# A change to a kernel

A Trainium2 kernel in raw Bass. Each change is traced through the code before it is run; then its result is given, and at the end why.

## The inputs

From the reference program:

~~~python
kernel_name = 'mk_vit_tower_d1_tok_img512_r4_12ab9f'
~~~

The reference program's inputs, by name, type and shape:

~~~text
x: float32 [64, 3, 224, 224]
L0_tok_W: float32 [128, 2352]
L0_tok_b: float32 [128]
L0_tok_class_token: float32 [1, 128]
L0_tok_pos_embed: float32 [65, 128]
L0_attn_Wqkv: float32 [4, 384, 128]
L0_attn_bqkv: float32 [4, 384]
L0_attn_W1: float32 [4, 512, 128]
L0_attn_b1: float32 [4, 512]
L0_attn_W2: float32 [4, 128, 512]
L0_attn_b2: float32 [4, 128]
L0_attn_g1: float32 [4, 128]
L0_attn_bt1: float32 [4, 128]
L0_attn_g2: float32 [4, 128]
L0_attn_bt2: float32 [4, 128]
L0_attn_g3: float32 [4, 128]
L0_attn_bt3: float32 [4, 128]
L0_ffn_gate_weight: float32 [128, 16]
L0_ffn_w1: float32 [16, 128, 128]
L0_ffn_b1: float32 [16, 128]
L0_ffn_w2: float32 [16, 128, 128]
L0_ffn_b2: float32 [16, 128]
~~~

## The kernel

This version passes the check below. Parts that the changes do not touch are left out, as marked.

~~~python
from contextlib import ExitStack
from typing import NamedTuple
import numpy as np
import concourse.bass as bass
from concourse import mybir
F32 = mybir.dt.float32
U32 = mybir.dt.uint32
ALU = mybir.AluOpType
ACT = mybir.ActivationFunctionType
X = mybir.AxisListType.X
B = 64
PATCHES = 64
SEQ = PATCHES + 1
D = 128
IN_D = 2352
MAIN = IN_D // D
REST = IN_D - MAIN * D
LAYERS, HEADS, HD, FF = 4, 8, 16, 512
EXPERTS, SLOTS, DFF = 16, 8, 128
EPS = 1e-5
HALVES = 2
IMG = 8
ITERS = B // (HALVES * IMG)
TILES = 4
SLOTN = TILES + 1
# ... lines 26 to 28 left out
UNITS = LAYERS * HALVES
PAIRS = TILES * HALVES
BLOCKS = MAIN + 1
SBANKS = 2
ACT_HEADS = 5
# ... lines 34 to 40 stand in the diff
VEC = {n: i for i, n in enumerate(("bq", "bk", "g1", "bt1", "g2", "bt2", "g3", "bt3", "b1_0", "b1_1", "b1_2", "b1_3"))}
NVEC = len(VEC)
ROW = {n: i for i, n in enumerate(("g1", "bt1", "g2", "bt2", "g3", "bt3"))}
NROW = len(ROW)
def shape_constants():
    c = np.zeros((D, CONST_W), np.float32)
    def put(name, a):
        at, n = CONST[name]
        a = np.asarray(a, np.float32)
        c[:a.shape[0], at:at + n] = a.reshape(a.shape[0], n)
# ... lines 51 to 60 left out
    one = np.zeros((D, SLOTN, IMG))
    for t in range(TILES):
        one[p, t, 2 * t + p // PATCHES] = 1
    one[np.arange(IMG), TILES, np.arange(IMG)] = 1
    put("onehot", one)
    put("headmask", p[:, None] // HD == np.arange(HEADS)[None, :])
    put("hsum", p[:, None] // HEADS == np.arange(IMG)[None, :])
    img = p // EXPERTS
# ... lines 69 to 108 stand in the diff
        return []
    return {
        "init": ["T0", "T1"],
        "proj": ["q0", "q1", "k0", "k1"],
        "cls1": ["score"], "cls2": ["heads"], "cls3": ["turn"],
        "mix2": ["turn", "turnc"], "mix3": ["mix0", "mix1", "mixc"],
        "norm2": ["T0", "T1"],
        "ffn0": ["h0", "h1", "h2", "h3"],
# ... lines 117 to 130 stand in the diff
            place[(it, seg, h, l, job)] = (b, count[b])
            n += 1
    return place
PLACE = psum_places()
class Signal:
    def __init__(self, sem, per, units, early=0):
        self.sem, self.per, self.units, self.early = sem, per, units, early
    def at(self, it, unit, k=None):
        return (it * self.units + unit) * self.per + (self.per if k is None else k) + self.early
# ... lines 140 to 145 left out
def vit_kernel(nc, x_main, x_rest, wp_main, wp_rest, cls0, pos, const, wqk, w1, w2, lvec, rows, gate, ew1, ew2, evec, out):
    ctx = ExitStack()
    with ctx:
        def sb(name, shape, dt=F32):
            return ctx.enter_context(nc.sbuf_tensor(name, shape, dt))
# ... lines 151 to 154 left out
        def signal(name, per=1, units=UNITS, early=0):
            return Signal(ctx.enter_context(nc.semaphore(name)), per, units, early)
        S = [ctx.enter_context(nc.psum_tensor(f"S{i}", [D, 2, 512], F32)) for i in range(SBANKS)]
# ... lines 158 to 166 left out
        vec = sb("vec", [D, LAYERS, NVEC])
        row = sb("row", [D, LAYERS, NROW, D])
        bq4 = sb("bq4", [D, LAYERS])
# ... lines 170 to 175 left out
        h0n = [both(f"h0n_{i}_", [D, SLOTN, D]) for i in range(2)]
# ... lines 177 to 192 left out
        r1 = both("r1", [D, SLOTN, D])
        nn = both("nn", [D, SLOTN, D])
# ... lines 195 to 203 left out
        mx = [sb(f"mx{i}", [D, HEADS]) for i in range(XB)]
        sm = [sb(f"sm{i}", [D, HEADS]) for i in range(XB)]
        aff = sb("aff", [D, SLOTN, EXPERTS])
        mxg = sb("mxg", [D, SLOTN])
        smg = sb("smg", [D, SLOTN])
        affT = sb("affT", [D, SEQ])
        gv = sb("gv", [D, SLOTS])
        gi = sb("gi", [D, SLOTS], U32)
# ... lines 212 to 219 stand in the diff
            return cst[:, at:at + n]
        ident = c_("ident")
        onehot = c_("onehot").rearrange("p (s i) -> p s i", s=SLOTN)
        HALF_E = EXPERTS // 2
        XIN = SLOTS * D
# ... lines 225 to 235 stand in the diff
        set_cls = signal("set_cls")
        set_dve = signal("set_dve")
        set_pool = signal("set_pool")
        filled = [signal(f"filled{b}") for b in range(RING)]
        drained = [signal(f"drained{b}") for b in range(RING)]
# ... lines 241 to 260 left out
        ln_mv = signal("ln_mv", 2, 1)
        ln_ve = signal("ln_ve", 2, 1)
        ln_rs = signal("ln_rs", 2, 1)
# ... lines 264 to 266 left out
        z_mid = signal("z_mid")
        z_in = signal("z_in")
        r3_in = signal("r3_in")
# ... lines 270 to 281 stand in the diff
        def jobs(it, seg, h, l, *names):
            return [job(it, seg, h, l, name) for name in names]
        def unit(h, l):
            return l * HALVES + h
        def nat(j):
            return range(0, 2) if j == 0 else range(2, SLOTN)
        def cols(j):
# ... lines 289 to 301 stand in the diff
                sp.dma_start(pixr[i][0:REST, :], x_rest[it * PAIRS + n]).then_inc(pix_in[i].sem, 16)
            sp.wait_ge(set_pool.sem, 2)
            load(0, 0)
            load(0, 1)
            for dst, src in ((cst[:], const), (vec[:], lvec), (big[0:IMG, 0:D], cls0.broadcast_to([IMG, D])),
                             (big[0:IMG, D:2 * D], pos[0:1, :].broadcast_to([IMG, D])),
                             (big[:, 4 * D:8 * D].rearrange("p (l d) -> p l d", l=LAYERS),
                              rows[:, :, NROW].broadcast_to([D, LAYERS, D])),
# ... lines 310 to 312 left out
                sp.dma_start(dst, src).then_inc(w_in.sem, 16)
            def reload(it, n):
                sp.wait_ge(patch_sum.sem, patch_sum.at(it, n - 2))
                load(it, n)
            def iteration(it, more):
                if more:
                    for n in range(PAIRS):
# ... lines 320 to 326 stand in the diff
                                     nn[h][PATCHES * a:PATCHES * (a + 1), 0:TILES, :]).then_inc(out_done[h].sem, 16)
                    sp.dma_start(o[:, :, 0, :], nn[h][0:IMG, TILES, :]).then_inc(out_done[h].sem, 16)
            for n in range(2, PAIRS):
                reload(0, n)
            for it in range(ITERS):
                iteration(it, it + 1 < ITERS)
            for h in range(HALVES):
                sp.wait_ge(out_done[h].sem, out_done[h].at(ITERS - 1, 0))
        @block.gpsimd
        def _(pool):
            for i in range(2):
                pool.memset(pixr[i][:], 1.0).then_inc(set_pool.sem, 1)
# ... lines 339 to 348 stand in the diff
                    pool.wait_ge(ln_ve.sem, ln_ve.at(u, 0, j + 1))
                    pool.tensor_tensor(r, r, c_("pow")[:, 0:len(s)], ALU.pow).then_inc(ln_rs.sem, 1)
            def row_(l, name):
                return row[:, l, ROW[name]:ROW[name] + 1, :].broadcast_to([D, SLOTN, D])
            def probabilities(it, n, t):
                g = (n * TILES + t) % XB
                pool.wait_ge(p_rec.sem, p_rec.at(it, n, t + 1))
                pool.tensor_tensor(P[g][:], P[g][:], sm[g][:].unsqueeze(2).broadcast_to([D, HEADS, SEQ]),
                                   ALU.mult).then_inc(p_mul.sem, 1)
# ... lines 358 to 364 stand in the diff
                        pool.wait_ge(R.drained, R.nth)
                    pool.tensor_tensor(qx[h][:].rearrange("p (i c) -> p i c", i=IMG)[:, :, 0:HEADS],
                                       qT[h][:, CHUNK * 2:TOK].unsqueeze(2).broadcast_to([D, IMG, HEADS]),
                                       c_("headmask").unsqueeze(1).broadcast_to([D, IMG, HEADS]),
                                       ALU.mult).then_inc(qx_in.sem, 1)
                elif seg == "keys":
                    for R in jobs(it, "proj", h, l, "k0", "k1"):
# ... lines 372 to 384 left out
                elif seg == "ffn0":
                    pool.wait_ge(ln_in.sem, ln_in.at(in_order[(it, "norm2", h, l)], 0))
                    pool.tensor_tensor(nn[h][:], zn[h][:], row_(l, "g2"), ALU.mult).then_inc(z_mid.sem, 1)
                    pool.wait_ge(z_mid.sem, z_mid.at(it, n))
                    pool.tensor_tensor(nn[h][:], nn[h][:], row_(l, "bt2"), ALU.add).then_inc(z_in.sem, 1)
                elif seg == "norm3":
                    pool.wait_ge(ln_in.sem, ln_in.at(in_order[(it, seg, h, l)], 0))
                    pool.tensor_tensor(xn[h][:, :, 0:D], nn[h][:], row_(l, "g3"), ALU.mult).then_inc(x_mid.sem, 1)
# ... lines 393 to 396 left out
        def _(act):
            def evacuate(it, seg, h, l, what, dst, bias=None, scale=1.0):
                J = job(it, seg, h, l, what)
                act.wait_ge(J.filled, J.nth)
                ps = J.bank
                src = ps[:, 0:dst.shape[-1]]
                if bias is None:
                    i = act.copy(dst, src)
                else:
                    i = act.activation(dst, src, ACT.Identity, bias=bias, scale=scale)
                i.then_inc(J.drained, 1)
            def v_(l, name):
                return vec[:, l, VEC[name]:VEC[name] + 1]
# ... lines 410 to 416 stand in the diff
                        evacuate(it, seg, h, l, f"T{j}", xT[h][:, cols(j)])
                elif seg == "proj":
                    for j in range(2):
                        evacuate(it, seg, h, l, f"q{j}", qT[h][:, cols(j)], bq4[:, l:l + 1], 0.25)
# ... lines 421 to 487 left out
                elif seg == "moe2":
                    for j in range(2):
                        evacuate(it, seg, h, l, f"T{j}", zT[h][:, cols(j)])
                elif seg == "moe3":
                    for R in jobs(it, "moe2", h, l, "gate"):
                        act.wait_ge(R.drained, R.nth)
                    act.activation(aff[:], aff[:], ACT.Exp).then_inc(moe_act.sem, 1)
                    J = job(it, seg, h, l, "aff")
                    act.wait_ge(J.filled, J.nth)
# ... lines 497 to 517 stand in the diff
                        for R in jobs(it, seg, h, l, f"up{u}"):
                            act.wait_ge(R.drained, R.nth)
                        v = hid[h][:, HALF_E * u:HALF_E * (u + 1), :]
# ... lines 521 to 546 stand in the diff
                    ready(j)
                    for s in nat(j):
                        ins = dve.bn_stats(st[h][:, s, :], source[:, s, 0:D])
                    ins.then_inc(ln_st.sem, 1)
                for j in range(2):
                    dve.wait_ge(ln_st.sem, ln_st.at(u, 0, j + 1))
                    for s in nat(j):
                        ins = dve.bn_aggr(mv[h][:, s, :], st[h][:, s, :])
# ... lines 555 to 561 stand in the diff
                    ins.then_inc(ln_in.sem, 1)
            def row_(l, name):
                return row[:, l, ROW[name], :]
            def sums(it, n, t):
                g = (n * TILES + t) % XB
                dve.wait_ge(p_exp.sem, p_exp.at(it, n, t + 1))
                dve.tensor_reduce(sm[g][:], P[g][:], X, ALU.add).then_inc(p_sum.sem, 1)
                dve.wait_ge(p_sum.sem, p_sum.at(it, n, t + 1))
                dve.reciprocal(sm[g][:], sm[g][:]).then_inc(p_rec.sem, 1)
            def heads(it, n, h, t):
# ... lines 572 to 585 stand in the diff
                    statistics(it, seg, h, l, h0n[it % 2][h], ready)
                    normalise(it, seg, h, l, "init", h0n[it % 2][h], xn[h])
                elif seg[:4] == "soft":
# ... lines 589 to 596 left out
                    dve.tensor_tensor(P[g][:].rearrange("p (b h) k -> p b h k", b=2), s4,
                                      mx[g][:].rearrange("p (b h) -> p b h", b=2).unsqueeze(3)
                                      .broadcast_to([D, 2, 4, SEQ]), ALU.subtract).then_inc(s_sub.sem, 1)
# ... lines 600 to 611 left out
                elif seg == "cls2":
# ... lines 613 to 616 left out
                    dve.tensor_scalar(Pc[h][:], Pc[h][:], sc[h][0:C, 3:4], None, ALU.mult).then_inc(cls_dve.sem, 1)
# ... lines 618 to 620 left out
                    dve.scalar_tensor_tensor(Vc[h][:, 0, :], ps[0:IMG, 0:SEQ], 0.0, c_("negc")[0:IMG, :],
                                             ALU.not_equal, ALU.mult).then_inc(cls_dve.sem, 1)
# ... lines 623 to 629 left out
                elif seg == "cls3":
# ... lines 631 to 635 left out
                    dve.tensor_scalar(LC[h][0:IMG, TILES, :], ident[0:IMG, 0:IMG], Ec[h][:, D:D + 1], None,
                                      ALU.mult).then_inc(cls_dve.sem, 1)
# ... lines 638 to 643 left out
                elif seg == "mix1":
# ... lines 645 to 648 left out
                    dve.scalar_tensor_tensor(U8[h][:], A8[h][:], 0.0,
                                             c_("neg").unsqueeze(1).broadcast_to([D, TILES, SEQ]),
                                             ALU.not_equal, ALU.mult).then_inc(u_in.sem, 1)
                    dve.tensor_tensor(A8[h][:], A8[h][:], c_("pos8").unsqueeze(1).broadcast_to([D, TILES, SEQ]),
                                      ALU.add).then_inc(u_in.sem, 1)
                    dve.wait_ge(u_in.sem, u_in.at(it, n, 2))
                    dve.tensor_tensor(U8[h][:], U8[h][:], A8[h][:], ALU.add).then_inc(u_in.sem, 1)
# ... lines 656 to 659 left out
                elif seg == "mix3":
# ... lines 661 to 676 left out
                    dve.scalar_tensor_tensor(r1[h][0:IMG, TILES, :], ps[0:IMG, 0:D], sc[h][0:IMG, 5:6],
                                             xn[h][0:IMG, TILES, 0:D], ALU.mult, ALU.add
                                             ).then_inc(J.drained, 1)
                elif seg == "norm1":
                    def ready(j):
                        for R in jobs(it, "mix3", h, l, *((f"mix{j}",) if j == 0 else ("mix1", "mixc"))):
# ... lines 683 to 697 stand in the diff
                                                           row_(l, "bt1"), ALU.mult, ALU.add)
                        ins.then_inc(y_in.sem, 1)
                    def ready(j):
                        dve.wait_ge(y_in.sem, y_in.at(it, n, j + 1))
                    statistics(it, seg, h, l, nn[h], ready)
                elif seg == "norm2":
                    normalise(it, seg, h, l, "norm1b", nn[h], zn[h])
                elif seg == "out":
                    dve.wait_ge(z_in.sem, z_in.at(it, n))
                    for j in range(2):
# ... lines 708 to 710 left out
                        if j == 1:
                            dve.tensor_tensor(r1[h][0:IMG, TILES, :], ps[0:IMG, 2 * D:3 * D],
                                              nn[h][0:IMG, TILES, :], ALU.add).then_inc(r3_in.sem, 1)
                        dve.tensor_tensor(r1[h][:, 2 * j:2 * j + 2, :],
                                          ps[:, 0:2 * D].rearrange("p (t d) -> p t d", t=2),
                                          nn[h][:, 2 * j:2 * j + 2, :], ALU.add).then_inc(J.drained, 1)
# ... lines 717 to 724 left out
                elif seg == "moe1":
                    dve.wait_ge(x_in.sem, x_in.at(it, unit(h, LAYERS - 1)))
                    dve.tensor_tensor(r1[h][:], h0n[it % 2][h][:], xn[h][:, :, 0:D], ALU.add).then_inc(r0_in.sem, 1)
# ... lines 728 to 730 left out
                elif seg == "moe2":
# ... lines 732 to 736 left out
                    dve.tensor_reduce(mxg[:], g3, X, ALU.max).then_inc(moe_dve.sem, 1)
                    dve.wait_ge(moe_dve.sem, moe_dve.at(it, h, 1))
                    dve.tensor_tensor(aff[:], g3, mxg[:].unsqueeze(2).broadcast_to([D, SLOTN, EXPERTS]),
                                      ALU.subtract).then_inc(J.drained, 1)
                elif seg == "moe3":
                    dve.wait_ge(moe_act.sem, moe_act.at(it, h, 1))
                    dve.tensor_reduce(smg[:], aff[:], X, ALU.add).then_inc(moe_dve.sem, 1)
                    dve.wait_ge(moe_dve.sem, moe_dve.at(it, h, 2))
                    dve.reciprocal(smg[:], smg[:]).then_inc(moe_dve.sem, 1)
                    dve.wait_ge(moe_dve.sem, moe_dve.at(it, h, 3))
                    dve.tensor_tensor(aff[:], aff[:], smg[:].unsqueeze(2).broadcast_to([D, SLOTN, EXPERTS]),
                                      ALU.mult).then_inc(moe_dve.sem, 1)
                    dve.wait_ge(moe_dve.sem, moe_dve.at(it, h, 4))
                    dve.tensor_tensor(AX, aff[:].unsqueeze(2).broadcast_to([D, SLOTN, IMG, EXPERTS]),
                                      onehot.unsqueeze(3).broadcast_to([D, SLOTN, IMG, EXPERTS]), ALU.mult
                                      ).then_inc(moe_dve.sem, 1)
                elif seg == "moe4":
                    for R in jobs(it, "moe3", h, l, "aff"):
# ... lines 755 to 764 stand in the diff
                    dve.tensor_tensor(OH[:], gf[:].unsqueeze(2).broadcast_to([D, SLOTS, D]),
# ... lines 766 to 777 stand in the diff
                    for u in range(2):
                        e = slice(HALF_E * u, HALF_E * (u + 1))
                        J = job(it, seg, h, l, f"{name}{u}")
                        dve.wait_ge(J.filled, J.nth)
                        ps = J.bank
                        dve.tensor_tensor(dst[:, e, :, :], ps[:, :].rearrange("p (e i s) -> p e i s", i=IMG, s=SLOTS),
# ... lines 784 to 795 stand in the diff
                    dve.tensor_tensor(nn[h][0:IMG, TILES, :], ps[0:IMG, 0:D], r1[h][0:IMG, TILES, :], ALU.add
                                      ).then_inc(J.drained, 1)
        @block.tensor
        def _(pe):
            mm = pe.matmul
            def patch(it, h, t, part):
                i = t % 2
                if part == 0:
                    pe.wait_ge(pix_in[i].sem, pix_in[i].at(it, (h * TILES + t) // 2))
                    if it + h + t > 0:
                        pe.wait_ge(patch_out.sem, patch_out.at(it, h * TILES + t - 1))
                for k in range(PIECE * part, min(PIECE * (part + 1), BLOCKS)):
                    if k < MAIN:
                        mm(pp[:, 0:D], pix[i][:, k, :], wpm[:, k, :], start=(k == 0), stop=False)
                    else:
                        mm(pp[:, 0:D], pixr[i][:], wpr[:], start=False, stop=True).then_inc(patch_sum.sem, 1)
            def to_T(it, seg, h, l, src):
                for j in range(2):
                    pe.wait_ge(ln_in.sem, ln_in.at(in_order[(it, seg, h, l)], 0, j + 1))
                    J = job(it, seg, h, l, f"T{j}")
                    pe.wait_ge(J.drained, J.before)
                    ps = J.bank
                    for i, s in enumerate(nat(j)):
                        if s < TILES:
                            ins = pe.transpose(ps[:, D * i:D * (i + 1)], src[:, s, 0:D], ident)
# ... lines 821 to 834 stand in the diff
                        for j in range(2):
                            if k == 0:
                                for R in jobs(it, *(("init", h, 0) if l == 0 else ("norm3", h, l - 1)), f"T{j}"):
                                    pe.wait_ge(R.drained, R.nth)
                            J = job(it, seg, h, l, f"{what}{j}")
                            pe.wait_ge(J.drained, J.before)
                            ps = J.bank
                            mm(ps[:, 0:width(j)], wq[:, l, k, :], xT[h][:, cols(j)], start=True, stop=True
# ... lines 843 to 860 left out
                elif seg == "cls1":
                    pe.wait_ge(qx_in.sem, qx_in.at(it, n))
                    J = job(it, seg, h, l, "score")
                    pe.wait_ge(J.drained, J.before)
# ... lines 865 to 870 left out
                elif seg == "cls2":
                    pe.wait_ge(cls_dve.sem, cls_dve.at(it, n, 4))
                    J = job(it, seg, h, l, "heads")
                    pe.wait_ge(J.drained, J.before)
# ... lines 875 to 877 left out
                elif seg == "cls3":
                    pe.wait_ge(cls_act.sem, cls_act.at(it, n))
                    J = job(it, seg, h, l, "turn")
                    pe.wait_ge(J.drained, J.before)
# ... lines 882 to 884 left out
                elif seg == "mix2":
                    pe.wait_ge(ec_in.sem, ec_in.at(it, n))
                    J = job(it, seg, h, l, "turn")
                    pe.wait_ge(J.drained, J.before)
# ... lines 889 to 893 left out
                    pe.wait_ge(J.drained, J.before)
# ... lines 895 to 898 left out
                elif seg == "mix3":
                    for R in jobs(it, "mix2", h, l, "turn", "turnc"):
                        pe.wait_ge(R.drained, R.nth)
                    if l > 0:
                        pe.wait_ge(x_in.sem, x_in.at(it, n - HALVES))
                    for j in range(2):
                        J = job(it, seg, h, l, f"mix{j}")
                        pe.wait_ge(J.drained, J.before)
# ... lines 907 to 914 left out
                    pe.wait_ge(J.drained, J.before)
# ... lines 916 to 925 left out
                elif seg[:3] == "ffn":
# ... lines 927 to 929 left out
                    for f in range(FF // D):
                        J = job(it, seg, h, l, f"h{f}")
                        pe.wait_ge(J.drained, J.before)
# ... lines 933 to 935 left out
                elif seg == "out":
                    for j in range(2):
# ... lines 938 to 940 left out
                        pe.wait_ge(J.drained, J.before)
# ... lines 942 to 950 left out
                elif seg == "moe2":
# ... lines 952 to 955 left out
                    pe.wait_ge(J.drained, J.before)
# ... lines 957 to 961 left out
                elif seg == "moe3":
                    pe.wait_ge(moe_dve.sem, moe_dve.at(it, h, 5))
                    J = job(it, seg, h, l, "aff")
                    pe.wait_ge(J.drained, J.before)
                    ps = J.bank
                    mm(ps[:, 0:1], AX[:, TILES].rearrange("p i e -> p (i e)"), xn[h][:, 0, D:D + 1], start=True,
                       stop=True)
                    for t in range(TILES):
                        ins = mm(ps[:, 1:SEQ], AX[:, t].rearrange("p i e -> p (i e)"), c_("stackI"), start=(t == 0),
# ... lines 971 to 977 stand in the diff
                        ps = J.bank
                        for k in range(4):
                            ins = pe.transpose(ps[:, D * k:D * (k + 1)], OH[:, 4 * u + k, :], ident)
                        ins.then_inc(J.filled, 1)
                    for u in range(2):
                        J = job(it, seg, h, l, f"ohc{u}")
                        pe.wait_ge(J.drained, J.before)
                        ps = J.bank
                        for k in range(4):
                            ins = pe.transpose(ps[0:IMG, D * k:D * (k + 1)], OHc[:, 4 * u + k, :], ident)
                        ins.then_inc(J.filled, 1)
# ... lines 989 to 1001 stand in the diff
                        pe.wait_ge(R.drained, R.nth)
                    for u in range(2):
                        J = job(it, seg, h, l, f"up{u}")
                        pe.wait_ge(J.drained, J.before)
                        ps = J.bank
                        for k in range(HALF_E):
                            e = HALF_E * u + k
                            ins = mm(ps[:, PATCHES * k:PATCHES * (k + 1)], ew1s[:, e, :],
                                     xin[h][:, e].rearrange("p i s -> p (i s)"), start=True, stop=True)
                        ins.then_inc(J.filled, 1)
                elif seg == "moe7":
                    for u in range(2):
                        pe.wait_ge(moe_act.sem, moe_act.at(it, h, 2 + u))
                        J = job(it, seg, h, l, f"down{u}")
                        pe.wait_ge(J.drained, J.before)
# ... lines 1017 to 1022 left out
                elif seg == "moe8":
                    for R in jobs(it, "moe7", h, l, "down0", "down1"):
                        pe.wait_ge(R.drained, R.nth)
                    for u in range(2):
                        J = job(it, seg, h, l, f"yT{u}")
                        pe.wait_ge(J.drained, J.before)
                        ps = J.bank
                        for k in range(4):
                            ins = pe.transpose(ps[:, D * k:D * (k + 1)], eo[:, 4 * u + k, :], ident)
                        ins.then_inc(J.filled, 1)
# ... lines 1033 to 1054 stand in the diff
    from concourse.bass_utils import run_bass_kernel_spmd as _run
    a = {k: np.asarray(v) for k, v in inputs.items()}
    pairs = B // 2
# ... lines 1058 to 1060 left out
    vecs = [a[L + "bqkv"][:, 0:D], a[L + "bqkv"][:, D:2 * D], a[L + "g1"], a[L + "bt1"], a[L + "g2"], a[L + "bt2"],
# ... lines 1062 to 1082 left out
    args = [nc.dram_tensor(k, v.shape, mybir.dt.from_np(v.dtype), kind="ExternalInput").ap() for k, v in arrays.items()]
    args.append(nc.dram_tensor("out", (B, SEQ, D), F32, kind="ExternalOutput").ap())
# ... lines 1085 to 1087 left out
~~~

## The check

Each version is built for the chip and then run in the instruction-level simulator with its race detector on. The run must end, and the outputs must be finite and agree with the reference within bounds. A version can fail by a data race, a semaphore race, a deadlock, NaN or inf, wrong values, a read of memory that it has not written, or a refusal by the build. The simulator fills memory that was never written with NaN and refuses most reads of bytes that still belong to an earlier tile.

## Change 1, to the kernel above

~~~diff
--- before.py
+++ after.py
@@ -34,7 +34,7 @@
 CONST = {}
 for _name, _n in (("ident", D), ("stackI", PATCHES), ("pos8", SEQ), ("neg", SEQ), ("posc", SEQ), ("negc", SEQ),
                   ("onehot", SLOTN * IMG), ("headmask", HEADS), ("hsum", IMG), ("target", D), ("targetc", IMG),
-                  ("pow", 16), ("par", 2)):
+                  ("pow", 16), ("imgsel", IMG), ("expsel", EXPERTS)):
     _at = sum(w for _, w in CONST.values())
     CONST[_name] = (_at, _n)
 CONST_W = sum(w for _, w in CONST.values())
@@ -69,40 +69,46 @@
     put("target", np.where(img[:, None] % 2 == p[None, :] // PATCHES, 1 + p[None, :] % PATCHES, -1))
     put("targetc", np.where(img[:, None] == np.arange(IMG)[None, :], 0, -1))
     put("pow", np.full((D, 16), -0.5))
-    put("par", np.stack([(p // HD) % 2 == 0, (p // HD) % 2 == 1], 1))
+    put("imgsel", img[:, None] == np.arange(IMG)[None, :])
+    put("expsel", p[:, None] % EXPERTS == np.arange(EXPERTS)[None, :])
     return c
-PIECE = 10
-def schedule():
-    def attn(it, h, l):
-        names = ("proj", "keys", "soft0", "cls1", "soft1", "cls2", "soft2", "cls3", "soft3", "mix1", "mix2", "mix3")
-        return [(n, it, h, l) for n in names]
-    def ffn(it, h, l):
-        return [(n, it, h, l) for n in ("norm1", "norm1b", "norm2", "ffn0", "ffn1", "out", "norm3")]
-    def moe(it, h):
-        return [(f"moe{k}", it, h, 0) for k in range(1, 10)]
-    def weave(*lists):
-        tagged = [((i + 0.5) / len(a), k, i, x) for k, a in enumerate(lists) for i, x in enumerate(a)]
+PIECE = 5
+PIECES = -(-BLOCKS // PIECE)
+ATTN = ("proj", "keys", "soft0", "cls1", "soft1", "cls2", "soft2", "cls3", "soft3", "mix1", "mix2", "mix3")
+FFN = ("norm1", "norm1b", "norm2", "ffn0", "ffn1", "out", "norm3")
+MOE = tuple(f"moe{k}" for k in range(1, 10))
+PATCH = tuple(f"patch{k}" for k in range(PIECES))
+WHEN = {}
+def schedule(engine):
+    def listed(names, *where):
+        return [(n, *where) for n in names]
+    def weave(slot, *lists):
+        tagged = []
+        for k, items in enumerate(lists):
+            at = 0
+            for i, x in enumerate(items):
+                at = max(at, WHEN.get((slot, engine, x[0]), (i + 0.5) / len(items)))
+                tagged.append((at, k, i, x))
         return [t[3] for t in sorted(tagged, key=lambda t: t[:3])]
     def patches(it, n):
-        if it >= ITERS:
-            return []
-        return [(f"patch{k}", it, n // TILES, n % TILES) for k in range(2)]
+        return listed(PATCH, it, n // TILES, n % TILES) if it < ITERS else []
     out = []
     for n in range(PAIRS):
         out += patches(0, n)
     for it in range(ITERS):
         if it == 0:
-            out += [("init", 0, 0, 0), ("init", 0, 1, 0)] + attn(0, 0, 0)
+            out += [("init", 0, 0, 0), ("init", 0, 1, 0)] + listed(ATTN, 0, 0, 0)
         for l in range(LAYERS):
-            out += weave(attn(it, 1, l), ffn(it, 0, l), patches(it + 1, 2 * l))
+            out += weave("layer", listed(ATTN, it, 1, l), listed(FFN, it, 0, l), patches(it + 1, 2 * l))
             if l + 1 < LAYERS:
-                out += weave(attn(it, 0, l + 1), ffn(it, 1, l), patches(it + 1, 2 * l + 1))
+                out += weave("layer", listed(ATTN, it, 0, l + 1), listed(FFN, it, 1, l), patches(it + 1, 2 * l + 1))
             else:
-                out += weave(ffn(it, 1, l), moe(it, 0), patches(it + 1, 2 * l + 1))
+                out += weave("last", listed(FFN, it, 1, l), listed(MOE, it, 0, 0), patches(it + 1, 2 * l + 1))
         if it + 1 < ITERS:
-            out += weave(moe(it, 1), [("init", it + 1, 0, 0)] + attn(it + 1, 0, 0) + [("init", it + 1, 1, 0)])
+            out += weave("turn", listed(MOE, it, 1, 0),
+                         listed(("init",) + ATTN, it + 1, 0, 0) + [("init", it + 1, 1, 0)])
         else:
-            out += moe(it, 1)
+            out += listed(MOE, it, 1, 0)
     return out
 def ring_jobs(seg, l):
     if seg == "norm3" and l + 1 == LAYERS:
@@ -117,14 +123,14 @@
         "ffn1": ["h0", "h1", "h2", "h3"],
         "out": ["out0", "out1"],
         "norm3": ["T0", "T1"],
-        "moe2": ["T0", "T1", "gate"], "moe3": ["aff"], "moe4": ["oh0", "oh1", "ohc0", "ohc1"],
-        "moe5": ["xin0", "xin1", "xin2", "xin3"], "moe6": ["up0", "up1"], "moe7": ["down0", "down1"],
-        "moe8": ["yT0", "yT1"], "moe9": ["sum0", "sum1", "sum2", "sum3", "sumc"],
+        "moe2": ["T0", "T1", "gate"], "moe3": ["aff"], "moe4": ["gates", "oh0", "oh1", "ohc0", "ohc1"],
+        "moe5": ["ohg", "ohcg", "xin0", "xin1", "xin2", "xin3"], "moe6": ["up0", "up1"], "moe7": ["down0", "down1"],
+        "moe8": ["yT0", "yT1"], "moe9": ["sum", "sumc"],
     }.get(seg, [])
 RING = 3
 def psum_places():
     place, count, n = {}, [0] * RING, 0
-    for seg, it, h, l in schedule():
+    for seg, it, h, l in schedule("pe"):
         for job in ring_jobs(seg, l):
             b = n % RING
             count[b] += 1
@@ -212,8 +218,12 @@
         gf = sb("gf", [D, SLOTS])
         OH = sb("OH", [D, SLOTS, D])
         OHc = sb("OHc", [D, SLOTS, IMG])
-        OHT = sb("OHT", [D, SLOTS, D])
-        OHcT = sb("OHcT", [IMG, SLOTS, D])
+        OHT = sb("OHT", [D, SLOTS * D])
+        OHcT = sb("OHcT", [IMG, SLOTS * D])
+        GX = sb("GX", [D, SLOTS, EXPERTS])
+        gG = sb("gG", [D, IMG])
+        OHG = sb("OHG", [D, IMG, PATCHES])
+        OHcG = sb("OHcG", [D, IMG, IMG])
         big = sb("big", [D, SLOTS * D])
         def c_(name):
             at, n = CONST[name]
@@ -225,11 +235,12 @@
         flat = [hT[h][:].rearrange("p f t -> p (f t)") for h in range(HALVES)]
         xin = [f[:, 0:XIN].rearrange("p (e i s) -> p e i s", e=EXPERTS, i=IMG) for f in flat]
         hid = [f[:, XIN:2 * XIN].rearrange("p (e r) -> p e r", e=EXPERTS) for f in flat]
-        Y = [f[:, 0:XIN].rearrange("p (s d) -> p s d", s=SLOTS) for f in flat]
+        Y = [f[:, 0:XIN].rearrange("p (i d) -> p i d", i=IMG) for f in flat]
         AX = big[:, 0:SLOTN * D].rearrange("p (s i e) -> p s i e", s=SLOTN, i=IMG)
-        eo = big[:].rearrange("p (s c) -> p s c", s=SLOTS)
-        eo4 = big[:].rearrange("p (s i e) -> p e i s", e=EXPERTS, i=IMG)
+        eo = big[:].rearrange("p (i c) -> p i c", i=IMG)
+        eo4 = big[:].rearrange("p (i s e) -> p e i s", e=EXPERTS, i=IMG)
         out_h = out.rearrange("(u t a) k d -> u t a k d", t=TILES, a=2)
+        wp_in = signal("wp_in", 16)
         w_in = signal("w_in", 16)
         pix_in = [signal(f"pix_in{i}", 32, PAIRS // 2) for i in range(2)]
         out_done = [signal(f"out_done{h}", 48, 1) for h in range(HALVES)]
@@ -270,12 +281,14 @@
         x_mid = signal("x_mid")
         x_in = signal("x_in")
         r0_in = signal("r0_in", 1, HALVES)
-        moe_dve = signal("moe_dve", 12, HALVES)
+        moe_dve = signal("moe_dve", 11, HALVES)
         moe_act = signal("moe_act", 3, HALVES)
         st_order = {(it, n, h, l): i for i, (n, it, h, l) in enumerate(
-            x for x in schedule() if x[0] in ("init", "norm1", "norm1b", "out", "moe1"))}
+            x for x in schedule("dve") if x[0] in ("init", "norm1", "norm1b", "out", "moe1"))}
+        rs_order = {(it, n, h, l): i for i, (n, it, h, l) in enumerate(
+            x for x in schedule("pool") if x[0] in ("init", "norm1", "norm1b", "out", "moe1"))}
         in_order = {(it, n, h, l): i for i, (n, it, h, l) in enumerate(
-            x for x in schedule() if x[0] in ("init", "norm2", "norm3", "moe2"))}
+            x for x in schedule("dve") if x[0] in ("init", "norm2", "norm3", "moe2"))}
         def job(it, seg, h, l, name):
             b, n = PLACE[(it, seg, h, l, name)]
             return Job(ringbank[b], filled[b].sem, drained[b].sem, n, n - 1)
@@ -289,13 +302,14 @@
             return slice(0, CHUNK) if j == 0 else slice(CHUNK, TOK)
         def width(j):
             return CHUNK if j == 0 else TOK - CHUNK
-        N_W = 17
+        N_WP = 4
+        N_W = 13
         block = ctx.enter_context(nc.Block())
         @block.sync
         def _(sp):
             for dst, src in ((wpr[:], wp_rest), (wpm[:], wp_main), (posn[0:PATCHES, :], pos[1:SEQ, :]),
                              (posn[PATCHES:D, :], pos[1:SEQ, :])):
-                sp.dma_start(dst, src).then_inc(w_in.sem, 16)
+                sp.dma_start(dst, src).then_inc(wp_in.sem, 16)
             def load(it, n):
                 i = n % 2
                 sp.dma_start(pix[i][:], x_main[it * PAIRS + n]).then_inc(pix_in[i].sem, 16)
@@ -320,7 +334,7 @@
                         reload(it + 1, n)
                 for h in range(HALVES):
                     o = out_h[it * HALVES + h]
-                    for R in jobs(it, "moe9", h, 0, "sum0", "sum1", "sum2", "sum3", "sumc"):
+                    for R in jobs(it, "moe9", h, 0, "sum", "sumc"):
                         sp.wait_ge(R.drained, R.nth)
                     for a in range(2):
                         sp.dma_start(o[:, a, 1:SEQ, :].rearrange("t j d -> j t d"),
@@ -339,10 +353,10 @@
             for z in (qx[0], EX[0], r1[0], r1[1], LC[0], LC[1]):
                 pool.memset(z[:], 0.0).then_inc(set_pool.sem, 1)
             def rstd(it, key, h):
-                u = st_order[key]
+                u = rs_order[key]
                 for j in range(2):
                     s = nat(j)
-                    pool.wait_ge(ln_mv.sem, ln_mv.at(u, 0, j + 1))
+                    pool.wait_ge(ln_mv.sem, ln_mv.at(st_order[key], 0, j + 1))
                     r = rs[h][:, s[0]:s[-1] + 1]
                     pool.tensor_scalar(r, mv[h][:, s[0]:s[-1] + 1, 1], EPS, 1.0, ALU.add, ALU.mult
                                        ).then_inc(ln_ve.sem, 1)
@@ -358,7 +372,7 @@
             pool.wait_ge(w_in.sem, 16 * N_W)
             pool.wait_ge(set_pool.sem, 8)
             pool.wait_ge(set_dve.sem, 1)
-            for seg, it, h, l in schedule():
+            for seg, it, h, l in schedule("pool"):
                 n = unit(h, l)
                 if seg == "proj":
                     for R in jobs(it, seg, h, l, "q1"):
@@ -410,7 +424,7 @@
             act.wait_ge(w_in.sem, 16 * N_W)
             act.wait_ge(set_pool.sem, 8)
             act.wait_ge(set_dve.sem, 1)
-            for seg, it, h, l in schedule():
+            for seg, it, h, l in schedule("act"):
                 n = unit(h, l)
                 if seg == "init":
                     for j in range(2):
@@ -497,21 +511,26 @@
                     ps = J.bank
                     act.copy(affT[:], ps[:, 0:SEQ]).then_inc(J.drained, 1)
                 elif seg == "moe4":
+                    evacuate(it, seg, h, l, "gates", gG[:])
                     for u in range(2):
-                        evacuate(it, seg, h, l, f"oh{u}", OHT[:, 4 * u:4 * u + 4, :].rearrange("p s c -> p (s c)"))
+                        J = job(it, seg, h, l, f"oh{u}")
+                        act.wait_ge(J.filled, J.nth)
+                        ps = J.bank
+                        act.copy(OHT[:].rearrange("p (i s e) -> p s i e", i=IMG, s=SLOTS)[:, 4 * u:4 * u + 4],
+                                 ps[:, :].rearrange("p (s i e) -> p s i e", s=4, i=IMG)).then_inc(J.drained, 1)
                     for u in range(2):
                         J = job(it, seg, h, l, f"ohc{u}")
                         act.wait_ge(J.filled, J.nth)
                         ps = J.bank
-                        act.copy(OHcT[:, 4 * u:4 * u + 4, :].rearrange("p s c -> p (s c)"), ps[0:IMG, :]
-                                 ).then_inc(J.drained, 1)
+                        act.copy(OHcT[:].rearrange("p (i s e) -> p s i e", i=IMG, s=SLOTS)[:, 4 * u:4 * u + 4],
+                                 ps[0:IMG, :].rearrange("p (s i e) -> p s i e", s=4, i=IMG)).then_inc(J.drained, 1)
                 elif seg == "moe5":
                     for t in range(TILES):
                         J = job(it, seg, h, l, f"xin{t}")
                         act.wait_ge(J.filled, J.nth)
                         ps = J.bank
                         act.copy(xin[h][:, :, 2 * t:2 * t + 2, :],
-                                 ps[:, 0:2 * D].rearrange("p (s a e) -> p e a s", s=SLOTS, a=2)
+                                 ps[:, 0:2 * D].rearrange("p (a s e) -> p e a s", s=SLOTS, a=2)
                                  ).then_inc(J.drained, 1)
                 elif seg == "moe6":
                     for u in range(2):
@@ -521,26 +540,28 @@
                         act.activation(v, v, ACT.Gelu_apprx_tanh).then_inc(moe_act.sem, 1)
                 elif seg == "moe8":
                     for u in range(2):
-                        evacuate(it, seg, h, l, f"yT{u}", Y[h][:, 4 * u:4 * u + 4, :].rearrange("p s d -> p (s d)"))
+                        evacuate(it, seg, h, l, f"yT{u}", Y[h][:, 4 * u:4 * u + 4, :].rearrange("p i d -> p (i d)"))
         @block.vector
         def _(dve):
-            dve.wait_ge(w_in.sem, 16 * N_W)
             for h in range(HALVES):
                 for z in (xT, zT):
                     dve.memset(z[h][:, TOK:WIDE], 0.0)
                 dve.memset(xn[h][:, :, D:D + 1], 1.0)
                 for i in range(2):
                     dve.memset(h0n[i][h][:, TILES, :], 0.0).then_inc(set_cls.sem, 1)
-            dve.wait_ge(set_cls.sem, 2 * HALVES)
-            for h in range(HALVES):
-                for i in range(2):
-                    dve.tensor_tensor(h0n[i][h][0:IMG, TILES, :], big[0:IMG, 0:D], big[0:IMG, D:2 * D], ALU.mult
-                                      ).then_inc(set_cls.sem, 1)
-            dve.tensor_tensor(row[:, :, ROW["bt2"], :], row[:, :, ROW["bt2"], :],
-                              big[:, 4 * D:8 * D].rearrange("p (l d) -> p l d", l=LAYERS), ALU.add)
-            dve.tensor_scalar(bq4[:], vec[:, :, VEC["bq"]], 0.25, None, ALU.mult).then_inc(set_dve.sem, 1)
             for i in range(SBANKS):
                 dve.memset(sc[i][:], 0.0).then_inc(s_sub.sem, 1)
+            dve.wait_ge(wp_in.sem, 16 * N_WP)
+            def setup():
+                dve.wait_ge(w_in.sem, 16 * N_W)
+                dve.wait_ge(set_cls.sem, 2 * HALVES)
+                for h in range(HALVES):
+                    for i in range(2):
+                        dve.tensor_tensor(h0n[i][h][0:IMG, TILES, :], big[0:IMG, 0:D], big[0:IMG, D:2 * D], ALU.mult
+                                          ).then_inc(set_cls.sem, 1)
+                dve.tensor_tensor(row[:, :, ROW["bt2"], :], row[:, :, ROW["bt2"], :],
+                                  big[:, 4 * D:8 * D].rearrange("p (l d) -> p l d", l=LAYERS), ALU.add)
+                dve.tensor_scalar(bq4[:], vec[:, :, VEC["bq"]], 0.25, None, ALU.mult).then_inc(set_dve.sem, 1)
             def statistics(it, seg, h, l, source, ready):
                 u = st_order[(it, seg, h, l)]
                 for j in range(2):
@@ -555,7 +576,7 @@
                     ins.then_inc(ln_mv.sem, 1)
             def normalise(it, seg, h, l, taken, source, dst):
                 for j in range(2):
-                    dve.wait_ge(ln_rs.sem, ln_rs.at(st_order[(it, taken, h, l)], 0, j + 1))
+                    dve.wait_ge(ln_rs.sem, ln_rs.at(rs_order[(it, taken, h, l)], 0, j + 1))
                     for s in nat(j):
                         ins = dve.tensor_scalar(dst[:, s, 0:D], source[:, s, 0:D], mv[h][:, s, 0:1], rs[h][:, s:s + 1],
                                                 ALU.subtract, ALU.mult)
@@ -572,14 +593,16 @@
                 g = (n * TILES + t) % XB
                 dve.wait_ge(p_mul.sem, p_mul.at(it, n, t + 1))
                 dve.tensor_reduce(A8[h][:, t, :], P[g][:].rearrange("p h k -> p k h"), X, ALU.add).then_inc(a_in.sem, 1)
-            for seg, it, h, l in schedule():
+            for seg, it, h, l in schedule("dve"):
                 n = unit(h, l)
                 C = IMG * HEADS
-                if seg == "patch1":
+                if seg == PATCH[-1]:
                     dve.wait_ge(patch_sum.sem, patch_sum.at(it, h * TILES + l))
                     dve.tensor_tensor(h0n[it % 2][h][:, l, :], pp[:, 0:D], posn[:], ALU.mult
                                       ).then_inc(patch_out.sem, 1)
                 elif seg == "init":
+                    if it == 0 and h == 0:
+                        setup()
                     def ready(j):
                         dve.wait_ge(patch_out.sem, patch_out.at(it, (h + 1) * TILES - 1))
                         dve.wait_ge(set_cls.sem, 4 * HALVES)
@@ -683,15 +706,16 @@
                             dve.wait_ge(R.drained, R.nth)
                     statistics(it, seg, h, l, r1[h], ready)
                 elif seg == "norm1b":
-                    if l == 0:
+                    if l == 0 and it > 0:
                         dve.wait_ge(out_done[h].sem, out_done[h].at(it, 0, 0))
                     for j in range(2):
+                        dve.wait_ge(ln_mv.sem, ln_mv.at(st_order[(it, "norm1", h, l)], 0, j + 1))
                         for s in nat(j):
                             ins = dve.scalar_tensor_tensor(nn[h][:, s, :], r1[h][:, s, :], mv[h][:, s, 0:1],
                                                            row_(l, "g1"), ALU.subtract, ALU.mult)
                         ins.then_inc(y_mid.sem, 1)
                     for j in range(2):
-                        dve.wait_ge(ln_rs.sem, ln_rs.at(st_order[(it, "norm1", h, l)], 0, j + 1))
+                        dve.wait_ge(ln_rs.sem, ln_rs.at(rs_order[(it, "norm1", h, l)], 0, j + 1))
                         dve.wait_ge(y_mid.sem, y_mid.at(it, n, j + 1))
                         for s in nat(j):
                             ins = dve.scalar_tensor_tensor(nn[h][:, s, :], nn[h][:, s, :], rs[h][:, s:s + 1],
@@ -755,10 +779,13 @@
                         dve.wait_ge(R.drained, R.nth)
                     dve.max(gv[:], affT[:]).then_inc(moe_dve.sem, 1)
                     dve.wait_ge(moe_dve.sem, moe_dve.at(it, h, 6))
+                    dve.tensor_tensor(GX[:], gv[:].unsqueeze(2).broadcast_to([D, SLOTS, EXPERTS]),
+                                      c_("expsel").unsqueeze(1).broadcast_to([D, SLOTS, EXPERTS]), ALU.mult
+                                      ).then_inc(moe_dve.sem, 1)
                     dve.max_index(gi[:], gv[:], affT[:]).then_inc(moe_dve.sem, 1)
-                    dve.wait_ge(moe_dve.sem, moe_dve.at(it, h, 7))
+                    dve.wait_ge(moe_dve.sem, moe_dve.at(it, h, 8))
                     dve.tensor_copy(gf[:], gi[:]).then_inc(moe_dve.sem, 1)
-                    dve.wait_ge(moe_dve.sem, moe_dve.at(it, h, 8))
+                    dve.wait_ge(moe_dve.sem, moe_dve.at(it, h, 9))
                     dve.tensor_tensor(OHc[:], gf[:].unsqueeze(2).broadcast_to([D, SLOTS, IMG]),
                                       c_("targetc").unsqueeze(1).broadcast_to([D, SLOTS, IMG]), ALU.is_equal
                                       ).then_inc(moe_dve.sem, 1)
@@ -766,12 +793,14 @@
                                       c_("target").unsqueeze(1).broadcast_to([D, SLOTS, D]), ALU.is_equal
                                       ).then_inc(moe_dve.sem, 1)
                 elif seg == "moe5":
-                    J = job(it, "moe4", h, l, "ohc1")
-                    dve.wait_ge(J.filled, J.nth)
-                    dve.tensor_tensor(OH[:], OH[:], gv[:].unsqueeze(2).broadcast_to([D, SLOTS, D]), ALU.mult
-                                      ).then_inc(moe_dve.sem, 1)
-                    dve.tensor_tensor(OHc[:], OHc[:], gv[:].unsqueeze(2).broadcast_to([D, SLOTS, IMG]),
-                                      ALU.mult).then_inc(moe_dve.sem, 1)
+                    for R in jobs(it, "moe4", h, l, "gates"):
+                        dve.wait_ge(R.drained, R.nth)
+                    for name, dst, w in (("ohg", OHG, PATCHES), ("ohcg", OHcG, IMG)):
+                        J = job(it, seg, h, l, name)
+                        dve.wait_ge(J.filled, J.nth)
+                        ps = J.bank
+                        dve.tensor_tensor(dst[:], ps[:, 0:IMG * w].rearrange("p (i t) -> p i t", i=IMG),
+                                          gG[:].unsqueeze(2).broadcast_to([D, IMG, w]), ALU.mult).then_inc(J.drained, 1)
                 elif seg in ("moe6", "moe7"):
                     hid4 = hid[h].rearrange("p e (i s) -> p e i s", i=IMG)
                     name, dst, k = ("up", hid4, 0) if seg == "moe6" else ("down", eo4, 1)
@@ -784,12 +813,11 @@
                                           ev[:, k, e].unsqueeze(2).unsqueeze(3).broadcast_to([D, HALF_E, IMG, SLOTS]),
                                           ALU.add).then_inc(J.drained, 1)
                 elif seg == "moe9":
-                    for t in range(TILES):
-                        J = job(it, seg, h, l, f"sum{t}")
-                        dve.wait_ge(J.filled, J.nth)
-                        ps = J.bank
-                        dve.tensor_tensor(nn[h][:, t, :], ps[:, 0:D], r1[h][:, t, :], ALU.add
-                                          ).then_inc(J.drained, 1)
+                    J = job(it, seg, h, l, "sum")
+                    dve.wait_ge(J.filled, J.nth)
+                    ps = J.bank
+                    dve.tensor_tensor(nn[h][:, 0:TILES, :], ps[:, :].rearrange("p (t d) -> p t d", t=TILES),
+                                      r1[h][:, 0:TILES, :], ALU.add).then_inc(J.drained, 1)
                     J = job(it, seg, h, l, "sumc")
                     dve.wait_ge(J.filled, J.nth)
                     ps = J.bank
@@ -821,14 +849,16 @@
                         else:
                             ins = pe.transpose(ps[:, D * i:D * i + IMG], src[0:IMG, s, 0:D], ident[0:IMG, 0:IMG])
                     ins.then_inc(J.filled, 1)
-            pe.wait_ge(w_in.sem, 16 * N_W)
-            pe.wait_ge(set_pool.sem, 8)
-            pe.wait_ge(set_dve.sem, 1)
-            for seg, it, h, l in schedule():
+            pe.wait_ge(wp_in.sem, 16 * N_WP)
+            for seg, it, h, l in schedule("pe"):
                 n = unit(h, l)
                 if seg[:5] == "patch":
-                    patch(it, h, l, int(seg[5]))
+                    patch(it, h, l, int(seg[5:]))
                 elif seg == "init":
+                    if it == 0 and h == 0:
+                        pe.wait_ge(w_in.sem, 16 * N_W)
+                        pe.wait_ge(set_pool.sem, 8)
+                        pe.wait_ge(set_dve.sem, 1)
                     to_T(it, seg, h, l, xn[h])
                 elif seg == "proj":
                     for k, what in enumerate(("q", "k")):
@@ -971,7 +1001,13 @@
                                  stop=(t == TILES - 1))
                     ins.then_inc(J.filled, 1)
                 elif seg == "moe4":
-                    pe.wait_ge(moe_dve.sem, moe_dve.at(it, h, 10))
+                    pe.wait_ge(moe_dve.sem, moe_dve.at(it, h, 7))
+                    J = job(it, seg, h, l, "gates")
+                    pe.wait_ge(J.drained, J.before)
+                    ps = J.bank
+                    mm(ps[:, 0:IMG], GX[:].rearrange("p s e -> p (s e)"), c_("imgsel"), start=True, stop=True
+                       ).then_inc(J.filled, 1)
+                    pe.wait_ge(moe_dve.sem, moe_dve.at(it, h, 11))
                     for u in range(2):
                         J = job(it, seg, h, l, f"oh{u}")
                         pe.wait_ge(J.drained, J.before)
@@ -989,13 +1025,27 @@
                 elif seg == "moe5":
                     for R in jobs(it, "moe4", h, l, "oh0", "oh1", "ohc0", "ohc1"):
                         pe.wait_ge(R.drained, R.nth)
+                    J = job(it, seg, h, l, "ohg")
+                    pe.wait_ge(J.drained, J.before)
+                    ps = J.bank
+                    for i in range(IMG):
+                        p = slice(PATCHES * (i % 2), PATCHES * (i % 2 + 1))
+                        ins = pe.transpose(ps[:, PATCHES * i:PATCHES * (i + 1)], OHT[p, D * i:D * (i + 1)], ident[p, p])
+                    ins.then_inc(J.filled, 1)
+                    J = job(it, seg, h, l, "ohcg")
+                    pe.wait_ge(J.drained, J.before)
+                    ps = J.bank
+                    for i in range(IMG):
+                        ins = pe.transpose(ps[:, IMG * i:IMG * (i + 1)], OHcT[:, D * i:D * (i + 1)],
+                                           ident[0:IMG, 0:IMG])
+                    ins.then_inc(J.filled, 1)
                     for t in range(TILES):
                         J = job(it, seg, h, l, f"xin{t}")
                         pe.wait_ge(J.drained, J.before)
                         ps = J.bank
-                        pair = slice(32 * t, 32 * t + 32)
-                        mm(ps[:, 0:2 * D], nn[h][:, t, :], OHT[:, :, pair], start=True, stop=False)
-                        mm(ps[:, 0:2 * D], nn[h][0:IMG, TILES, :], OHcT[:, :, pair], start=False, stop=True
+                        pair = slice(2 * D * t, 2 * D * (t + 1))
+                        mm(ps[:, 0:2 * D], nn[h][:, t, :], OHT[:, pair], start=True, stop=False)
+                        mm(ps[:, 0:2 * D], nn[h][0:IMG, TILES, :], OHcT[:, pair], start=False, stop=True
                            ).then_inc(J.filled, 1)
                 elif seg == "moe6":
                     for R in jobs(it, "moe5", h, l, "xin0", "xin1", "xin2", "xin3"):
@@ -1033,22 +1083,21 @@
                 elif seg == "moe9":
                     for R in jobs(it, "moe8", h, l, "yT0", "yT1"):
                         pe.wait_ge(R.drained, R.nth)
-                    pe.wait_ge(moe_dve.sem, moe_dve.at(it, h, 12))
-                    for t in range(TILES):
-                        J = job(it, seg, h, l, f"sum{t}")
-                        pe.wait_ge(J.drained, J.before)
-                        ps = J.bank
-                        pair = slice(32 * t, 32 * t + 32)
-                        for s in range(SLOTS):
-                            ins = mm(ps[:, 0:D], OH[pair, s, :], Y[h][pair, s, :], start=(s == 0),
-                                     stop=(s == SLOTS - 1))
-                        ins.then_inc(J.filled, 1)
+                    for R in jobs(it, "moe5", h, l, "ohg", "ohcg"):
+                        pe.wait_ge(R.drained, R.nth)
+                    J = job(it, seg, h, l, "sum")
+                    pe.wait_ge(J.drained, J.before)
+                    ps = J.bank
+                    for i in range(IMG):
+                        t, a = i // 2, i % 2
+                        ins = mm(ps[PATCHES * a:PATCHES * (a + 1), D * t:D * (t + 1)], OHG[:, i, :], Y[h][:, i, :],
+                                 start=True, stop=True)
+                    ins.then_inc(J.filled, 1)
                     J = job(it, seg, h, l, "sumc")
                     pe.wait_ge(J.drained, J.before)
                     ps = J.bank
-                    for s in range(SLOTS):
-                        ins = mm(ps[0:IMG, 0:D], OHc[:, s, :], Y[h][:, s, :], start=(s == 0),
-                                 stop=(s == SLOTS - 1))
+                    for i in range(IMG):
+                        ins = mm(ps[0:IMG, 0:D], OHcG[:, i, :], Y[h][:, i, :], start=(i == 0), stop=(i == IMG - 1))
                     ins.then_inc(J.filled, 1)
 def kernel(**inputs):
     import concourse.bacc as _bacc
~~~

### Trace

1. The diff in order.
 - Constants: `par` goes; `imgsel` (8 columns) and `expsel` (16) come.
 - `PIECE` goes from 10 to 5. `schedule(engine)` uses an empty `WHEN`. Ring jobs change: `gates`, `ohg`, `ohcg`, and one `sum` for four.
 - Buffers: `OHT` and `OHcT` are flat; `GX`, `gG`, `OHG`, `OHcG` are new; `Y`, `eo`, `eo4` are ordered by image.
 - Semaphores: `wp_in` is new, `moe_dve` has 11 per unit, `rs_order` is new, `N_WP`=4 and `N_W`=13.
 - SP: four DMAs move to `wp_in`; the output waits are on `sum`, `sumc`.
 - Pool: `rstd` uses `rs_order`.
 - ACT: moe4, moe5 and moe8 evacuations change.
 - DVE: `setup()` moves into the first init; norm1b waits change; moe4, moe5 and moe9 change.
 - PE: early waits, moe4, moe5 and moe9 change.

2. Does the schedule differ between engines? `WHEN.get(...)` always returns `(i + 0.5) / len(items)`, which rises with i, so `max` changes nothing. All four engines get one list, and `rs_order` equals `st_order`. Attention, ffn and moe keep their relative places; only the patch parts multiply. BLOCKS = 18+1 = 19, so PIECES = 4.

3. Patch parts: part 0 runs k=0..4, part 1 k=5..9, part 2 k=10..14, part 3 k=15..18. The last k is 18, with `stop=True` and `patch_sum`. `start` is only at k=0. The group stays open in `pp` while other matmuls run; `pp` is separate from the `ringbank` jobs. DVE reads at `PATCH[-1]` = "patch3". `int(seg[5:])` is 3. Part 0 of the next patch waits for `patch_out`, whose DVE item stands earlier in the common list. No cycle arises. SP's `reload` waits for patch n-2, also earlier; the middle case n=5 waits for `patch_sum` of n=3 before overwriting `pix[1]`.

4. Are early patches fed? PE now waits only for `wp_in` at 64. Four DMAs, `wpr`, `wpm` and two halves of `posn`, add 16 each, so 64 means that all have landed. `pixr` is memset by pool, SP waits for `set_pool` 2 before loading, and PE waits for `pix_in`; that chain replaces the removed wait for `set_pool` 8. DVE needs `posn` and `pp`: `wp_in` and `patch_sum` cover them. 17 - 4 = 13 matches `N_W`.

5. Can the late `set_dve` hang? ACT and pool stop until it is 1. DVE reaches it in `setup()` after eight patches, which need PE, SP and only pool's first memsets, issued before its wait. SP issues the remaining weights before the reloads, with no wait on ACT. PE waits for `set_dve` only at init. `set_cls`: four memsets, wait for 4, four multiplies, 8 in all; `ready` waits for `4 * HALVES` = 8. The `sc` memsets come earlier and remain the first `s_sub` increments. This holds.

6. norm1b: the skipped wait was `out_done.at(0, 0, 0)` = 0, always met. From it=1 the value is 48·it, all three stores of each earlier iteration. The added `ln_mv` wait names statistics that the same queue issued at norm1, so it closes a same-engine read and cannot hang.

7. `moe_dve` by hand: max 1, sum 2, reciprocal 3, multiply 4, AX 5, `gv` 6, GX 7, `max_index` 8, `gf` 9, OHc 10, OH 11. Waits: GX after 6, copy after 8, compare after 9, PE gates after 7, PE transposes after 11. Nothing follows in moe5 or moe9, so `per`=11 is exact. For it=1, h=0, the base is 22.

8. Gates: partition p is (image, expert). `GX[p,s,e]` is gv only where p%16 == e. The matmul gives `ps[(s e), i]` = gv[(i,e), s]. It is K=128, M=128, N=8, in one bank. ACT copies 8 columns to `gG`. Correct.

9. Layout: `OH[:, 4u+k, :]` transposed gives columns (s i e), 4·8·16 = 512. The destination `(i s e) -> p s i e` has shape [128,4,8,16] on both sides. `OHcT` is the same on 8 partitions. xin: columns 256t..256t+255 are (a s e) of images 2t and 2t+1; `target` keeps image 2t+a in partition half a, so `nn[:, t]` supplies the right tokens. The rearrangement `p e a s` matches [128,16,2,8].

10. `ohg`: for i=0 the input is partitions 0..63; for i=7 it is 64..127, columns 896..1023, with `ident[p, p]`, a 64×64 identity on the same partitions. Output is [128, 64] at column 64i, ending at 512, one bank. The starts 0 and 64 are legal row positions. Question: do alternating row tiles collide? The Trainium skill's PSUM page says that two TensorE writes from different row tiles into one bank and quadrant can raise a collision. Here i=0 and i=1 write the same bank and all quadrants with K=64 in different row halves, and nothing waits between them. This is a real hazard on the silicon. Both writes are on one TensorE queue at disjoint columns, where matmuls start and complete in program order; whether the check models row-tile concurrency is not shown. This stays open as a risk.

11. `ohcg`: [8,128] transposed to [128,8], using `ident[0:8,0:8]`. DVE multiplies `ps` viewed (i t) by `gG` broadcast; only one tensor input is in PSUM. It waits for `gates` drained, so gG is written first, and for each fill. `OHG` becomes [(s e), i, token].

12. Ring order in PE equals the job lists: gates, oh0, oh1, ohc0, ohc1; ohg, ohcg, xin0..3. With three banks xin1 shares ohg's bank and waits for DVE's drain, which needs only gates and ohg. No circular wait.

13. Down: eo4 stores index 128i+16s+e; `eo[:, i, :]` is image i with (s e). Transposes give `Y[:, i, :]` = [(s e), d]. Both match OHG.

14. Sum: i=0 writes partitions 0..63, columns 0..127; i=3 writes 64..127, columns 128..255; i=7 ends at column 511. K=128, M=64. Each `start=True` clears bits over the bank and written quadrants, but not data; every product is complete in one matmul, so nothing is lost. Row 64a+j is token j of image 2t+a. `sumc` accumulates eight images into 8 rows; OHcG is zero off its own image. DVE reads 512 columns as (t d), matching `r1[:, 0:4]`. SP waits for both drains.

15. Single buffers across halves: OHG's rewrite for h=1 follows PE's ohg fill, issued after moe9 of h=0. gG's rewrite follows GX of h=1, issued on DVE after moe5 of h=0. GX's rewrite follows the gates drain waited for in moe5. OH and OHc rewrites follow DVE's ohg fill wait. OHT's rewrite follows later PE fills. PE completion in program order carries the orders of OHG, OH, OHc and OHT.

16. Space grows by 512+32+2048+256+88 = 2936 bytes per partition; the total cannot be formed. Uses of `par` in left-out lines cannot be seen; no printed line uses it.

17. Weighed: semaphores, layouts and orders close. The riskiest new access is the half-partition transpose in `ohg`; its reads are closed by the waits for `oh0` and `oh1` drained, while the row-tile question rests on the checker. The forecast is a pass, with a bank conflict as the main alternative.

Verdict before the run: it passes the check (chance of passing: 77 in 100).

### Result

The version failed with a data race.

~~~text
PsumBankConflict: PSUM bank conflict (core 0): PE WRITE(ring1) and the earlier PE WRITE(ring1) both use PSUM bank 5, partitions 0-31, and nothing orders them: the earlier instruction is PE instruction #1016 and engine PE is only synchronized with PE instructions through #1013. PSUM collision: two Tensor Engine matmuls from different row tiles (stationary operands at SBUF partitions 0 and 64, tiling mode 64x128) write the same PSUM bank quadrant (partitions 0-127 and 0-127) without ordering. The PE array runs different row tiles of one tiling mode concurrently; on trn2 this is NRT error 1004 (PSUM_COLLISION) at 4 or more fp32 columns per matmul and silently wrong sums at 1-2 columns.
Prior Instruction I-11565 :  PE Matmult wait:S[drained1]>=70 out=[dt.float32@ring1_set:[[512, 128], [1, 64]]] in=[dt.float32@cst_set:[[684, 64], [1, 64]], dt.float32@OHT_set:[[1024, 64], [1, 128]]] start_tensor_calc=True stop_tensor_calc=True is_transpose=True tile_size=(64, 128) tile_position=(0, 0) 
Current Instruction I-11566 :  PE Matmult out=[dt.float32@ring1_set+64:[[512, 128], [1, 64]]] in=[dt.float32@cst_set+43840:[[684, 64], [1, 64]], dt.float32@OHT_set+65664:[[1024, 64], [1, 128]]] start_tensor_calc=True stop_tensor_calc=True is_transpose=True tile_size=(64, 128) tile_position=(64, 0) 
~~~

## Trying a fix

Step 10 found this hazard. The message's I-11565 and I-11566 are `ohg`'s transposes for i=0 and i=1: SBUF partitions 0 and 64, tiling mode 64x128, both into `ring1`, PSUM bank 5. A repair must use one row tile: multiply all 128 rows by `ident[:, p]`.

~~~diff
--- before.py
+++ after.py
@@ -1031,5 +1031,6 @@
                     for i in range(IMG):
                         p = slice(PATCHES * (i % 2), PATCHES * (i % 2 + 1))
-                        ins = pe.transpose(ps[:, PATCHES * i:PATCHES * (i + 1)], OHT[p, D * i:D * (i + 1)], ident[p, p])
+                        ins = mm(ps[:, PATCHES * i:PATCHES * (i + 1)], OHT[:, D * i:D * (i + 1)], ident[:, p],
+                                 start=True, stop=True)
                     ins.then_inc(J.filled, 1)
                     J = job(it, seg, h, l, "ohcg")
~~~

All eight products now contract over 128 partitions from partition 0, so no second row tile exists. The 64 columns of `ident[:, p]` select the same half of `OHT`; the other half is finite and adds zero. Each product is complete in one matmul, so later `start=True` flags lose nothing. Jobs, counts and space stay unchanged. The remaining risk is a later fault in `moe5` or `moe9` that the stop hid; a pass is likelier. Chance of passing: 86 in 100.

The patched version passed the check.

The run confirms that the full-height products remove the reported conflict and keep every value within the check's bounds; the patched version was not run on a chip. The patch cures the fault and gives up only the half-height transposes. "A repair must use one row tile" is too strong: even and odd images in jobs with separate banks, or a wait between the writes, would also keep the row tiles apart.

## Why change 1 failed

The rule stands in the message and on the Trainium skill's PSUM page: different row tiles of one tiling mode may not write one bank and quadrant unordered, and disjoint columns do not help. By the page this is a fault on the chip too, though this kernel was not run on one. Before the change, `moe9` did slice rows with `pair`, but each `sum{t}` was a ring job of its own: neighbouring jobs had different banks, and reuse waited for a drain.

The trace in hindsight. Step 10 called the pair "a real hazard on the silicon", and then left it open because "whether the check models row-tile concurrency is not shown". The stated check has a race detector and fails a version for a data race, so the step should have ended as the finding.

Its comfort, that "matmuls start and complete in program order", does not keep writes of different row tiles apart. The Trainium skill's tensor engine page has tiles of different row groups start about 4 ns apart and overlap. The slice `p` and the single `ps` were enough to show it before the run. Step 17 repeated the error: its "semaphores, layouts and orders close" is false of these writes, which nothing orders, and it ranks the conflict as a mere alternative.

Step 14 did not ask the matching question about `sum`. There K=128 with output halves 0 and 64 gives column tiles on disjoint partitions of one bank, which is allowed, and the patched version keeps those lines.

To carry over. When a change slices TensorE operands by partition range and several matmuls or transposes write one PSUM bank, compare their row tiles. Different row tiles of one tiling mode writing the same bank and quadrant with nothing to order them are a conflict, even at disjoint columns and in program order.
